# A change to a kernel

A Trainium2 kernel in raw Bass. Each change is traced through the code before it is run; then its result is given, and at the end why.

## The inputs

From the reference program:

~~~python
kernel_name = 'mk_adaln_attn_ffn_d1_seqx_r8_e2ea29'
~~~

The reference program's inputs, by name, type and shape:

~~~text
x: float32 [8, 128, 128]
fside_BxSxS_0: float32 [8, 128, 128]
itok_B_18_1004: int32 [8]
condB_tauraws: float32 [8]
cond_256: float32 [8, 32]
condB_bn2: float32 [8]
cond_1024: float32 [8, 128]
L0_cond_Wq: float32 [128, 128]
L0_cond_bq: float32 [128]
L0_cond_Wk: float32 [128, 128]
L0_cond_bk: float32 [128]
L0_cond_Wv: float32 [128, 128]
L0_cond_bv: float32 [128]
L0_cond_Wo: float32 [128, 128]
L0_cond_bo: float32 [128]
L0_cond_b_prev: float32 [1, 1, 128]
L0_cond_b_self: float32 [1, 1, 128]
L0_attn_wq: float32 [128, 128]
L0_attn_wkv: float32 [256, 128]
L0_attn_wo: float32 [128, 128]
L0_attn_gamma: float32 [128]
L0_attn_beta: float32 [128]
L0_cond2_tau_ctx: float32 []
L0_cond2_Wg: float32 [128, 256]
L0_cond2_bg: float32 [128]
L0_cond2_Wn1: float32 [32, 128]
L0_cond2_bn1: float32 [32]
L0_cond2_Wsoma: float32 [128, 128]
L0_cond2_bsoma: float32 [128]
L0_cond2_Wtemp: float32 [128, 128]
L0_cond2_btemp: float32 [128]
L0_cond2_Wout: float32 [128, 128]
L0_cond2_gamma: float32 [128]
L0_cond2_beta: float32 [128]
L0_ffn_W1: float32 [8, 128, 512]
L0_ffn_b1: float32 [8, 512]
L0_ffn_W2: float32 [8, 512, 128]
L0_ffn_b2: float32 [8, 128]
L0_ffn_Wr: float32 [128, 8]
L0_ffn_br: float32 [8]
~~~

## The kernel

This version passes the check below. Parts that the changes do not touch are left out, as marked.

~~~python
from contextlib import ExitStack
import concourse.bass as bass
from concourse import mybir
ALU = mybir.AluOpType
ACT = mybir.ActivationFunctionType
AX = mybir.AxisListType
F32 = mybir.dt.float32
BF16 = mybir.dt.bfloat16
I32 = mybir.dt.int32
U32 = mybir.dt.uint32
def fused_layer(nc, A, out):
    NB, T, D = A["x"].shape
    H = 16
    DH = D // H
    G = 4
    HALF = NB // 2
    HT = HALF * T
    NT = NB * T
# ... lines 19 to 28 left out
    with ctx:
        sb = lambda name, shape, dt=F32: ctx.enter_context(nc.sbuf_tensor("t_" + name, shape, dt))
        sem = lambda name: ctx.enter_context(nc.semaphore(name))
# ... lines 32 to 51 left out
        ecols = sb("ecols", [128, 8])
        EQ, EK, ES, EO, EWQ, EWK = range(6)
# ... lines 54 to 60 left out
        s2T = sb("s2T", [128, NT])
        qd = sb("qd", [128, NT])
        prodT = sb("prodT", [128, NT])
        Qv = sb("Qv", [128, G, NT])
        Ks = sb("Ks", [128, NT])
# ... lines 66 to 116 left out
        ctxT = s2T
        mod = sb("mod", [128, NB, ND])
        tempT = attnT
        somaT = qd
# ... lines 121 to 158 left out
        q_room = flat(Qv, "p g t -> p (g t)")
        w_room = flat(Qw, "p g t -> p (g t)")
        v_room = flat(v_pad, "p b h e -> p (b h e)")
        vw_room = flat(vw_pad, "p b h e -> p (b h e)")
        p_room = flat(P, "p n t -> p (n t)")
        cut3 = lambda room, at, n, m: room[:, at:at + n * m].rearrange("p (n m) -> p n m", n=n)
        NG = 4
        Gb = q_room[:, 0:NG * ND * D].rearrange("p (k d c) -> p k d c", k=NG, d=ND)
        gateT, h1T, oT = (v_room[:, i * NT:(i + 1) * NT] for i in range(3))
        h1T = h1T[0:NH1]
        o_raw = cut3(v_room, 3 * NT, NB, D)
        zs = cut3(p_room, 0, TILES, ROW)
        W1 = cut3(w_room, 0, NE, FF)
        W2 = W2_all[:]
        wgate = cut3(prodT[:], 0, NB, D)
        ys = cut3(vw_room, 0, TILES, D)
        hsT = cut3(vw_room, TILES * D, 2, FF)
        W1_tile = cut3(vw_room, TILES * D + 2 * FF, 2, FF)
        sel = cut3(Kw[:], 0, NB, T)
        xb = x_tok
        b_dram = dram("b_dram", (3, NE, D), BF16)
        z_dram = dram("z_dram", (TILES * 128, ROW))
        ps = [ctx.enter_context(nc.psum_tensor(f"ps{i}", [128, 512], F32)) for i in range(8)]
        NM = 3
        MAX_BANKS, SCORE_BANKS = ps[0:NM], ps[NM:2 * NM]
        ZS_CUTS = (0, 2, 7, TILES)
        zs_part = lambda i: sum(i >= c for c in ZS_CUTS[1:])
        UNITS = G * NB
        TICKS = UNITS // 2
        PD = 2
        GROUPS = (range(0, HALF), range(HALF, NB - 1), range(NB - 1, NB))
        LAG_SCORES, LAG_VALUES = 3, 4
        batch_at = lambda t, lag: (t - lag) // 2 if (t - lag) % 2 == 0 and 0 <= t - lag < TICKS else None
        evac_batch = lambda t: batch_at(t, LAG_VALUES + 1)
        norm_batch = lambda t: batch_at(t, LAG_VALUES + 2)
        HAND = (TICKS, TICKS + LAG_VALUES)
        WINDOW_AT = TICKS + 2
        window_batch = lambda t, lag: t - WINDOW_AT - lag if 0 <= t - WINDOW_AT - lag < NB else None
        TURNS = WINDOW_AT + NB + 2
# ... lines 198 to 207 stand in the diff
                order += [(f"pvtr_{b}", 6 + b % 2), (f"attnT_{b}", 6 + b % 2)]
            b = batch_at(t, LAG_VALUES)
            if b is not None:
                order += [(f"val_{b}", 6 + b % 2)]
            order += {7: [("vp_1", 6)], 9: [("ss_1", 7)], 11: [("wT", 6)], 13: [("bo", 7)], 15: [("wF", 6)]}.get(t, [])
            if t == HAND[0]:
                order += [("bw", 2), ("hq_0", 0), ("hk_0", 1), ("hv_0", 2)]
            if t == WINDOW_AT + 1:
                order += [("wO", 6)]
            if t == HAND[1]:
                order += [("hq_1", 6), ("hk_1", 7), ("hv_1", 6)]
            order += {HAND[1] + 2: [("wC1", 7)], HAND[1] + 3: [("wC2", 6)], HAND[1] + 4: [("wR", 7)],
                      FRONT_AT: [("x1T_0", 6)], FRONT_AT + 1: [("ctxT_0", 7), ("gate_0", 6)],
                      FRONT_AT + 2: [("h1_0", 7)]}.get(t, [])
            w = window_batch(t, 1)
            if w is not None:
                order += [(f"wval_{w}", 4 + w % 2)]
            w = window_batch(t, 2)
            if w is not None:
                order += [(f"y_{w}", 4 + w % 2)]
        later = ["mod_0", "x1T_1", "ctxT_1", "h1_1", "mod_1", "gate_1",
                 "tg_0", "o_0", "tg_1", "o_1", "tg_2", "oT_0", "o_2", "oT_1", "lg_0", "lg_1", "rank"]
        order += [(name, 6 + n % 2) for n, name in enumerate(later)]
        order += [("soma_0", 4), ("soma_1", 5)]
        job = {}
        served = [0] * 8
        for name, bank in order:
            job[name] = (bank, served[bank])
            served[bank] += 1
        bank_full = [sem(f"bank_full{i}") for i in range(8)]
        bank_read = [sem(f"bank_read{i}") for i in range(8)]
        bank_of = lambda name: ps[job[name][0]]
        def job_wait_free(eng, name):
            bank, n = job[name]
            if n:
                eng.wait_ge(bank_read[bank], n)
        def job_full(ins, name):
            ins.then_inc(bank_full[job[name][0]], 1)
# ... lines 246 to 249 left out
        def job_wait_read(eng, name):
            eng.wait_ge(bank_read[job[name][0]], job[name][1] + 1)
        ld_len, ld_wq, ld_wk, ld_wv = sem("ld_len"), sem("ld_wq"), sem("ld_wk"), sem("ld_wv")
        ld_s2 = [sem("ld_s2_0"), sem("ld_s2_1")]
# ... lines 254 to 258 left out
        consts_ready, mask_ready, pos_ready = sem("consts_ready"), sem("mask_ready"), sem("pos_ready")
# ... lines 260 to 263 left out
        qv_vector, qv_pool = sem("qv_vector"), sem("qv_pool")
# ... lines 265 to 268 left out
        dve_step, pool_step = sem("dve_step"), sem("pool_step")
# ... lines 270 to 299 left out
        piece = lambda buf, p: buf[..., PIECES[p][0] * T:(PIECES[p][-1] + 1) * T]
# ... lines 301 to 361 left out
        def _(pool):
# ... lines 363 to 368 left out
            pool.affine_select(ident[:], ident[:], pattern=[[1, 128]], compare_op=ALU.is_equal, fill=0.0,
                               base=0, channel_multiplier=-1).then_inc(consts_ready, 1)
# ... lines 371 to 379 left out
            def select_tokens(p):
                pool.wait_ge(valid_ready, 1)
                pool.wait_ge(consts_ready, 1)
# ... lines 383 to 385 left out
            def queries(p, gs):
                job_wait_read(pool, f"q_{p}")
                pool.wait_ge(colmask_ready, 1)
                for g in gs:
                    m = pool.tensor_scalar(piece(Qv[:, g, :], p), piece(qd, p), colmask[:, g:g + 1], None, ALU.mult)
                m.then_inc(qv_pool, 1)
# ... lines 392 to 400 left out
            queries(0, range(G - 1, G))
            zero_values(0)
            queries(1, range(G - 1, G))
            pool.wait_ge(consts_ready, 1)
            pool.tensor_copy(identb[:], ident[:]).then_inc(consts_ready, 1)
            count_values(0)
            select_tokens(2)
            queries(2, range(G - 2, G))
# ... lines 409 to 418 left out
            def between(b):
# ... lines 420 to 450 left out
                if b == 4:
                    pool.wait_ge(ld_g1, 32)
                    job_wait_full(pool, "trX_1")
# ... lines 454 to 482 left out
            def window_queries(half):
                job_wait_read(pool, f"hq_{half}")
                pool.tensor_scalar(cut(Qw[:, G - 1, :], half), cut(qd, half), colmask[:, G - 1:G], None,
# ... lines 486 to 492 left out
            job_wait_full(pool, "trS2_1")
# ... lines 494 to 520 left out
            job_wait_read(pool, "soma_1")
            cs = tokens_of(GROUPS[2])
            pool.tensor_tensor(gateT[:, cs], gateT[:, cs], somaT[:, cs], ALU.mult).then_inc(gated_soma_ready, 1)
            inverse_std(1, GROUPS[1])
            inverse_std(1, GROUPS[2])
            norm_z(0)
            norm_z(1)
            pool.wait_ge(slot_ready, 1)
            pool.wait_ge(gate_ready, 1)
            pool.wait_ge(z_ready, 2)
            pool.wait_ge(token_no, 1)
            pool.wait_ge(z_zeroed, 16)
            for b in range(NB):
                pool.indirect_dma_start(out=z_dram, out_offset=bass.IndirectOffsetOnAxis(slot[:, b:b + 1], 0),
                                        in_=rows[:, b, :], in_offset=None).then_inc(z_out, 16)
            for i in range(TILES):
                pool.wait_ge(y_read, i + 1)
                pool.indirect_dma_start(
                    out=out.rearrange("b s c -> (b s) c"),
                    out_offset=bass.IndirectOffsetOnAxis(zs[:, i, TOKEN:TOKEN + 1].bitcast(U32), 0),
                    in_=ys[:, i, :], in_offset=None, bounds_check=NT - 1, oob_is_err=False).then_inc(y_out, 16)
            pool.wait_ge(y_out, 16 * TILES)
        @block.tensor
        def _(pe):
            def transposes(name, src, count):
                job_wait_free(pe, name)
                for i in range(count):
                    m = pe.transpose(bank_of(name)[:, i * 128:(i + 1) * 128], src(i), ident[:])
                job_full(m, name)
            def dense(name, lhsT, rhs, cols_):
                job_wait_free(pe, name)
                job_full(pe.matmul(bank_of(name)[:, 0:cols_], lhsT, rhs, start=True, stop=True), name)
            def four_batches(name, half, lhsT, rhs, n):
                job_wait_free(pe, name)
                for i in range(HALF):
                    b = half * HALF + i
                    m = pe.matmul(bank_of(name)[:, i * n:(i + 1) * n], lhsT(b), rhs(b), start=True, stop=True)
                job_full(m, name)
# ... lines 559 to 565 stand in the diff
            def some_batches(name, batches, lhsT, rhs):
                job_wait_free(pe, name)
                for i, b in enumerate(batches):
# ... lines 569 to 574 stand in the diff
                pe.wait_ge(sel_ready, p + 1)
                pe.wait_ge(ld_x[p // 2], 16)
                some_batches(f"trX_{p}", PIECES[p], lambda b: x_tok[:, b, :], lambda b: sel[:, b, :])
            def input_biases():
                pe.wait_ge(ld_wq, 16)
                pe.wait_ge(ld_wk, 16)
                job_wait_read(pe, "rowsT")
                job_wait_free(pe, "bcols")
                bank = bank_of("bcols")
                pe.matmul(bank[:, EQ:EQ + 1], wqkv[:, 0, :], cols[:, BSELF:BSELF + 1], start=True, stop=True)
                pe.matmul(bank[:, EK:EK + 1], wqkv[:, 1, :], cols[:, BPREV:BPREV + 1], start=True, stop=True)
                job_full(pe.matmul(bank[:, ES:ES + 1], wqkv[:, 1, :], cols[:, BSELF:BSELF + 1], start=True, stop=True), "bcols")
            def project_q(p):
                job_wait_read(pe, f"trS2_{p}")
                dense(f"q_{p}", wqkv[:, 0, :], piece(s2T, p), len(PIECES[p]) * T)
            def project_k(p):
                job_wait_read(pe, f"trX_{p}")
                dense(f"k_{p}", wqkv[:, 1, :], piece(xT, p), len(PIECES[p]) * T)
            def project_self_k(half):
                job_wait_read(pe, f"trS2_{half + 1}")
                dense(f"ks_{half}", wqkv[:, 1, :], cut(s2T, half), HT)
            def project_self_v(half):
                pe.wait_ge(ld_wv, 16)
                four_batches(f"vs_{half}", half, tok(s2T), always(wqkv[:, 2, :]), D)
            def project_v(half):
                job_wait_read(pe, f"trX_{half + 1}")
                four_batches(f"vp_{half}", half, tok(xT), always(wqkv[:, 2, :]), D)
            def self_scores(half):
                job_wait_read(pe, f"ks_{half}")
                four_batches(f"ss_{half}", half, tok(prodT), always(headsum[:]), H)
            def row_scores_free(t):
                b = 2 * t // G
                p = piece_of(b)
                if 2 * t == PIECES[p][0] * G:
                    pe.wait_ge(qv_vector, p + 1)
                    pe.wait_ge(qv_pool, p + 1)
                    job_wait_read(pe, f"k_{p}")
                if t == 0:
                    for name in ("bcols", "q_0"):
                        job_wait_read(pe, name)
                if 2 * t + 1 >= NM:
# ... lines 616 to 625 stand in the diff
                b, s = u // G, strip(u % G)
                m = pe.matmul(MAX_BANKS[u % NM][:, g * T:(g + 1) * T], Qv[s, g, b * T:(b + 1) * T],
                              Ks[s, b * T:(b + 1) * T], start=True, stop=True)
                if g == G - 1:
                    m.then_inc(max_full, 1)
            def score(u, g):
                b, s = u // G, strip(u % G)
                pe.matmul(SCORE_BANKS[u % NM][:, g * T:(g + 1) * T], Ks[s, b * T:(b + 1) * T],
                          Qv[s, g, b * T:(b + 1) * T], start=(g == 0), stop=False)
            def both_scores(t):
                first, second = t < TICKS, 0 <= t - LAG_SCORES < TICKS
                if first:
                    row_scores_free(t)
                if second:
                    scores_free(t - LAG_SCORES)
                for g in range(G):
                    for i in range(2):
                        if first:
                            row_score(2 * t + i, g)
                        if second:
                            score(2 * (t - LAG_SCORES) + i, g)
            def scores_shifted(t):
                if t == 0:
                    pe.wait_ge(consts_ready, 2)
                pe.wait_ge(negm_ready, t + 1)
                for u in (2 * t, 2 * t + 1):
                    b, j = u // G, u % G
                    for g in range(G):
                        h = G * j + g
                        m = pe.matmul(SCORE_BANKS[u % NM][:, g * T:(g + 1) * T], negm[:, b, h:h + 1].broadcast_to([128, 128]),
                                      identb[:], start=False, stop=(g == G - 1))
                    m.then_inc(scores_full, 1)
            def values(t):
                b = 2 * t // G
                pe.wait_ge(scores_read, 2 * t + 2)
                if t % 2 == 0:
                    job_wait_free(pe, f"val_{b}")
                    if b % HALF == 0:
# ... lines 664 to 687 left out
            def window_biases():
# ... lines 689 to 692 left out
                added = ecols[:, EO:EO + 1]
# ... lines 694 to 773 left out
                transposes(f"x1T_{half}", lambda i: x1[:, half * HALF + i, :], HALF)
            def context(half):
                if half == 0:
                    pe.wait_ge(ema_ready, 1)
                by_batch(f"ctxT_{half}", half, [lambda b: x1[:, b, :]], [ema[:, 0, :]], T)
            def hidden(half):
                if half == 0:
                    job_wait_read(pe, "wC1")
                    job_wait_read(pe, "wC2")
                job_wait_read(pe, f"x1T_{half}")
                name = f"h1_{half}"
                job_wait_free(pe, name)
                job_full(pe.matmul(bank_of(name)[0:NH1, :], wn1T[:], cut(x1T, half), start=True, stop=True), name)
            def input_gate(half):
                if half == 0:
                    job_wait_read(pe, "wC1")
                job_wait_read(pe, f"ctxT_{half}")
                by_batch(f"gate_{half}", half, [tok(x1T), tok(ctxT)], [wC[:, 0, :], wC[:, 1, :]], D)
            def modulation(half):
                job_wait_read(pe, f"h1_{half}")
                by_batch(f"mod_{half}", half, [tok(h1T)], [wn2T[:]], ND)
            def soma(half):
                job_wait_read(pe, f"y_{NB - 2 + half}")
                dense(f"soma_{half}", wC[:, 2, :], cut(x1T, half), HT)
            def traces(b):
                pe.wait_ge(blend_vector, b + 1)
                pe.wait_ge(blend_pool, b + 1)
                if b == 0:
                    pe.wait_ge(window_read, UNITS)
                group = [b in batches for batches in GROUPS].index(True)
                i = b - GROUPS[group][0]
                for d in range(ND):
                    m = pe.matmul(ps[group][:, i * T:(i + 1) * T], Gb[:, b % NG, d, :],
                                  ema[:, 1 + d, :], start=(d == 0), stop=(d == ND - 1))
                m.then_inc(blend_used, 1)
            def gate_of(group):
                pe.wait_ge(traces_read, group + 1)
                cs = tokens_of(GROUPS[group])
                dense(f"tg_{group}", wC[:, 3, :], tempT[:, cs], cs.stop - cs.start)
# ... lines 813 to 828 stand in the diff
                if b is not None:
# ... lines 830 to 843 stand in the diff
                if t == 4:
                    project_self_k(1)
                if t == 5:
                    project_self_v(1)
                if 0 <= t - LAG_SCORES < TICKS:
                    scores_shifted(t - LAG_SCORES)
                if 0 <= t - LAG_VALUES < TICKS:
                    values(t - LAG_VALUES)
                if t == 7:
                    project_v(1)
                if t == 9:
                    self_scores(1)
                if t == 11:
                    weights_transposed()
                if t == 13:
                    output_biases()
                if t == 15:
                    weights_product()
                if b is not None:
                    pe.wait_ge(attn_ready, b + 1)
                    transposes(f"attnT_{b}", lambda k: attn[:, b % 2, :], 1)
                w = window_batch(t, 0)
                if w is not None:
                    window_scores(w)
                if t == HAND[0]:
                    window_biases()
                    project_window(0)
                    project_window_v(0)
                if t == WINDOW_AT + 1:
                    weights_window_out()
                if t == HAND[1]:
                    project_window(1)
                    project_window_v(1)
                if t == HAND[1] + 2:
                    trace_weights()
                if t == HAND[1] + 3:
                    small_weights()
                if t == HAND[1] + 4:
                    router_job()
# ... lines 883 to 968 left out
                              start=True, stop=False)
                    for c in range(FC):
                        m = pe.matmul(o, hsT[:, n % 2, c * 128:(c + 1) * 128],
                                      W2[:, bass.ds(e, 1), c, :].rearrange("p a f -> p (a f)"), start=False,
                                      stop=(c == FC - 1))
                    m.then_inc(y_full, 1)
        @block.scalar
        def _(act):
            col = lambda a: a.rearrange("(p o) -> p o", o=1)
            act.dma_start(len_i[:], A["itok_B_18_1004"].partition_broadcast(128)).then_inc(ld_len, 16)
            act.dma_start(wqkv[:, 0, :], A["L0_cond_Wq"]).then_inc(ld_wq, 16)
            flat_row = lambda a: a.rearrange("(o c) -> o c", o=1)
            for i, a in ((BQ, flat_row(A["L0_cond_bq"])), (BK, flat_row(A["L0_cond_bk"])),
                         (BPREV, A["L0_cond_b_prev"].rearrange("a b c -> (a b) c")),
                         (BSELF, A["L0_cond_b_self"].rearrange("a b c -> (a b) c"))):
                act.dma_start(bias_rows[i:i + 1, :], a).then_inc(ld_rows, 16)
            def evac(name, dst, bias=None, rows=128):
                add = {} if bias is None else {"bias": bias}
                job_wait_full(act, name)
                fn = ACT.Copy if bias is None else ACT.Identity
                job_read(act.activation(dst, bank_of(name)[0:rows, 0:dst.shape[-1]], fn, **add), name)
            def self_values(half):
                name = f"vs_{half}"
                job_wait_full(act, name)
                job_read(act.activation(v_self[:, batches_of(half), :].rearrange("p b (d h) -> p b h d", h=H),
                                        bank_of(name)[:, :].rearrange("p (b h d) -> p b h d", b=HALF, d=DH), ACT.Copy), name)
            def values_masked(half):
                name = f"vp_{half}"
                job_wait_full(act, name)
                act.wait_ge(vpad_zero, half + 1)
                for b in range(half * HALF, half * HALF + HALF):
                    src = bank_of(name)[:, (b % HALF) * D:(b % HALF + 1) * D].rearrange("p (h d) -> p h d", d=DH)
                    for odd in range(2):
                        m = act.activation(v_pad[:, b, odd:H:2, 16 * odd:16 * odd + DH], src[:, odd:H:2, :], ACT.Copy,
                                           scale=valid[:, b:b + 1])
                job_read(m, name)
            def queries(buf, half, g, done):
                m = act.activation(buf[:, g, half * HT:half * HT + HT], cut(qd, half), ACT.Copy, scale=colmask[:, g:g + 1])
# ... lines 1007 to 1018 stand in the diff
            def values_evac(b):
                if b >= 2:
                    job_wait_full(act, f"pvtr_{b - 2}")
                job_wait_full(act, f"val_{b}")
                job_read(act.copy(pv_sb[:, b % 2, :], bank_of(f"val_{b}")[:, 0:2 * T]), f"val_{b}")
            def window_weights(w):
                for j in range(G):
                    act.wait_ge(window_full, G * w + j + 1)
                    if w >= 2 and j == 0:
                        job_wait_full(act, f"wval_{w - 2}")
                    act.activation(P[:, (G * w + j) % NP, :], ps[j][:, :], ACT.Sigmoid, scale=SCALE).then_inc(window_read, 1)
            def window_projections(half):
                if half == 0:
                    job_wait_read(act, "bw")
                evac(f"hq_{half}", cut(qd, half), ecols[:, EWQ:EWQ + 1])
                evac(f"hk_{half}", cut(Kw, half), ecols[:, EWK:EWK + 1])
                job_wait_read(act, f"hq_{half}")
                queries(Qw, half, G - 2, qw_scalar)
            def gelu(name, buf, rows, bias, half):
                job_wait_full(act, name)
                job_read(act.activation(cut(buf, half), bank_of(name)[0:rows, :], ACT.Gelu,
                                        bias=cols[0:rows, bias:bias + 1]), name)
            def gate_sigmoid(half):
                bs = batches_of(half)
                job_wait_read(act, f"gate_{half}")
                act.activation(wgate[:, bs, :], wgate[:, bs, :], ACT.Sigmoid).then_inc(gate_sig, 1)
            def mod_sigmoid(half):
                bs = batches_of(half)
                job_wait_read(act, f"mod_{half}")
                act.activation(mod[:, bs, :], mod[:, bs, :], ACT.Sigmoid).then_inc(mod_sig, 1)
# ... lines 1049 to 1061 stand in the diff
                    evac("q_2", piece(qd, 2), ecols[:, EQ:EQ + 1])
                if t == 3:
                    evac("k_2", piece(Ks, 2), ecols[:, EK:EK + 1])
                if 0 <= t - LAG_SCORES < TICKS:
                    weights_of(2 * (t - LAG_SCORES))
                    weights_of(2 * (t - LAG_SCORES) + 1)
                if t == 5:
                    self_values(1)
                if t == 7:
                    values_masked(1)
                b = evac_batch(t)
                if b is not None:
                    values_evac(b)
                if t == EMA_AT:
                    act.wait_ge(tau_ready, 1)
                    act.wait_ge(diff_ready, 1)
                d = t - EMA_AT
                if 0 <= d <= ND:
                    m = act.activation(ema[:, d, :], diff[:], ACT.Exp, scale=tau2[:, d:d + 1])
                    if d == ND:
                        m.then_inc(ema_exp, 1)
                if t == EMA_AT + 4:
                    act.wait_ge(blend_sub, 1)
                    act.activation(blend[:], blend[:], ACT.Exp).then_inc(blend_exp, 1)
                if t >= 2 and t % 2 == 0 and t // 2 - 1 < NB:
                    b = t // 2 - 1
                    act.wait_ge(sshift_ready, b + 1)
                    if b == 0:
                        act.wait_ge(valid_ready, 2)
                    act.activation(w_self[:, b, :], sshift[:, b, :], ACT.Exp, scale=self_scale[:, b:b + 1]).then_inc(wself_ready, 1)
                b = norm_batch(t)
                if b is not None:
                    job_wait_full(act, f"attnT_{b}")
                    job_read(act.copy(attnT[:, b * T:(b + 1) * T], bank_of(f"attnT_{b}")[:, 0:T]), f"attnT_{b}")
                w = window_batch(t, 0)
                if w is not None:
                    window_weights(w)
                if t == HAND[0]:
                    window_projections(0)
                if t == HAND[1]:
                    window_projections(1)
                if t == FRONT_AT:
                    act.wait_ge(ld_c, 16 * 11)
                    evac("x1T_0", cut(x1T, 0))
                if t == FRONT_AT + 1:
                    evac("ctxT_0", cut(ctxT, 0))
# ... lines 1108 to 1110 left out
            evac("x1T_1", cut(x1T, 1))
            evac("ctxT_1", cut(ctxT, 1))
# ... lines 1113 to 1141 left out
            evac("oT_0", cut(oT, 0))
# ... lines 1143 to 1149 left out
            evac("oT_1", cut(oT, 1))
# ... lines 1151 to 1163 left out
        def _(dve):
            counts = {}
            def link(ins, s=dve_step):
                counts[id(s)] = counts.get(id(s), 0) + 1
                ins.then_inc(s, 1)
                dve.wait_ge(s, counts[id(s)])
            def link_job(ins, name):
                job_read(ins, name)
                job_wait_read(dve, name)
            def evac_transposes(name, dst):
                job_wait_full(dve, name)
                job_read(dve.tensor_copy(dst, bank_of(name)[:, 0:dst.shape[-1]]), name)
            dve.wait_ge(pos_ready, 2)
            dve.wait_ge(ld_len, 16)
            link(dve.tensor_copy(len_f[:], len_i[:]))
            link(dve.tensor_scalar(valid[:], len_f[:], pidx[:, 0:1], None, ALU.is_gt), valid_ready)
            def select_token_0(p):
                for b in PIECES[p]:
                    m = dve.scalar_tensor_tensor(sel[0:1, b, :], pos_row[:], len_f[0:1, b:b + 1], sel[0:1, b, :],
                                                 ALU.is_ge, ALU.add)
                m.then_inc(sel_ready, 1)
            def queries(buf, of, name, gs, done):
                job_wait_read(dve, name)
                for g in gs:
                    m = dve.tensor_scalar(of(buf[:, g, :]), of(qd), colmask[:, g:g + 1], None, ALU.mult)
                m.then_inc(done, 1)
            dve.wait_ge(consts_ready, 1)
            for b in PIECES[0]:
                m = dve.tensor_scalar(sel[:, b, :], ident[:], valid[:, b:b + 1], None, ALU.mult)
            link(m)
            select_token_0(0)
            job_wait_full(dve, "rowsT")
            job_read(dve.tensor_copy(cols[:, 0:NROWS], bank_of("rowsT")[:, 0:NROWS]), "rowsT")
            dve.wait_ge(mask_ready, 1)
            dve.tensor_reduce(colmask[:], headsum[:].rearrange("p (j g) -> p g j", g=G), AX.X, ALU.add).then_inc(colmask_ready, 1)
            job_wait_read(dve, "rowsT")
            job_wait_full(dve, "bcols")
            dve.tensor_tensor(ecols[:, EQ:EK + 1], bank_of("bcols")[:, EQ:EK + 1], cols[:, BQ:BK + 1], ALU.add)
            job_read(dve.tensor_tensor(ecols[:, ES:ES + 1], bank_of("bcols")[:, ES:ES + 1], cols[:, BK:BK + 1], ALU.add), "bcols")
            evac_transposes("trX_0", piece(xT, 0))
# ... lines 1204 to 1213 stand in the diff
                job_wait_full(dve, name)
                job_wait_read(dve, f"q_{half + 1}")
                job_read(dve.scalar_tensor_tensor(cut(prodT, half), bank_of(name)[:, :], ecols[:, ES:ES + 1], cut(qd, half),
                                                  ALU.add, ALU.mult), name)
            def self_sums(half):
                name = f"ss_{half}"
                job_wait_full(dve, name)
                job_read(dve.tensor_scalar(nself[:, batches_of(half), :].rearrange("p b h -> p (b h)"),
                                           bank_of(name)[:, 0:HALF * H], -1.0, None, ALU.mult), name)
            def row_max(t):
                dve.wait_ge(max_full, 2 * t + 2)
                for u in (2 * t, 2 * t + 1):
                    b, j = u // G, u % G
                    dve.tensor_reduce(mx[:, b, G * j:G * j + G], MAX_BANKS[u % NM][:, :].rearrange("p (g t) -> p g t", g=G),
                                      AX.X, ALU.max).then_inc(max_read, 1)
            def shift(t):
                b = 2 * t // G
                hs = slice(2 * t % G * G, 2 * t % G * G + 2 * G)
                if b % HALF == 0:
                    job_wait_read(dve, f"ss_{half_of(b)}")
                dve.wait_ge(max_read, 2 * t + 2)
                dve.scalar_tensor_tensor(negm[:, b, hs], mx[:, b, hs], -1.0, nself[:, b, hs], ALU.mult, ALU.min).then_inc(negm_ready, 1)
                if t % 2 == 1:
                    dve.wait_ge(negm_ready, t + 1)
                    dve.tensor_tensor(sshift[:, b, :], negm[:, b, :], nself[:, b, :], ALU.subtract).then_inc(sshift_ready, 1)
            def normalise(b):
                name = f"pvtr_{b}"
                k = b % 2
                pvt = bank_of(name)[:, 0:H * 16].rearrange("p (h e) -> p e h", e=16)
                dh = lambda ap: ap.rearrange("p (d h) -> p d h", h=H)
                dve.wait_ge(wself_ready, b + 1)
                dve.wait_ge(wv_ready, b + 1)
                job_wait_full(dve, name)
                link(dve.tensor_tensor(den[:, k, :], pvt[:, DH, :], w_self[:, b, :], ALU.add))
                dve.reciprocal(rden[:, k, :], den[:, k, :]).then_inc(rden_ready, 1)
                link_job(dve.tensor_tensor(dh(wv[:, k, :]), pvt[:, 0:DH, :], dh(wv[:, k, :]), ALU.add), name)
                dve.wait_ge(rden_ready, b + 1)
                dve.tensor_tensor(dh(attn[:, k, :]), dh(wv[:, k, :]), bc_mid(rden[:, k, :], DH), ALU.mult).then_inc(attn_ready, 1)
# ... lines 1252 to 1264 left out
            def output_biases():
# ... lines 1266 to 1268 left out
                job_read(dve.tensor_tensor(ecols[:, EO:EO + 1], bank[:, D:D + 1], cols[:, BO:BO + 1], ALU.add), "bo")
# ... lines 1270 to 1272 left out
            def window_biases():
# ... lines 1274 to 1276 left out
                job_read(dve.tensor_copy(ecols[:, EWQ:EWK + 1], bank[:, D:D + 2]), "bw")
# ... lines 1278 to 1311 left out
                link(dve.scalar_tensor_tensor(x1[:, b, :], x1[:, b, :], mv[:, b, 0:1], gamma1[:], ALU.subtract, ALU.mult))
                dve.scalar_tensor_tensor(x1[:, b, :], x1[:, b, :], rstd[:, b:b + 1], xb[:, b, :], ALU.mult, ALU.add)\
                    .then_inc(x1_ready, 1)
            def gate_sums(half):
                name = f"gate_{half}"
                bs = batches_of(half)
                job_wait_full(dve, name)
                job_read(dve.tensor_tensor(wgate[:, bs, :], bank_of(name)[:, :].rearrange("p (b c) -> p b c", b=HALF),
                                           bc_mid(bg_bc[:], HALF), ALU.add), name)
            def mod_sums(half):
                bs = batches_of(half)
                name = f"mod_{half}"
                job_wait_full(dve, name)
                job_read(dve.tensor_tensor(mod[:, bs, :], bank_of(name)[:, 0:HALF * ND].rearrange("p (b c) -> p b c", b=HALF),
                                           bc_mid(bn2_bc[:], HALF), ALU.add), name)
            def gated_inputs(half):
                bs = batches_of(half)
                dve.wait_ge(gate_sig, half + 1)
                dve.tensor_tensor(wgate[:, bs, :], wgate[:, bs, :], x1[:, bs, :], ALU.mult).then_inc(gated_ready, 1)
            def modulate(half):
                bs = batches_of(half)
                dve.wait_ge(mod_sig, half + 1)
                dve.tensor_scalar(mod[:, bs, :], mod[:, bs, :], 0.5, None, ALU.add).then_inc(mod_ready, 1)
            def blended(b):
                if b % HALF == 0:
                    dve.wait_ge(gated_ready, half_of(b) + 1)
                    dve.wait_ge(mod_ready, half_of(b) + 1)
                if b >= NG:
                    dve.wait_ge(blend_used, b - NG + 1)
                for d in range(ND - PD):
                    m = dve.scalar_tensor_tensor(Gb[:, b % NG, d, :], wgate[:, b, :], mod[:, b, d:d + 1],
                                                 blend[:, d, :], ALU.mult, ALU.mult)
                m.then_inc(blend_vector, 1)
            def gated_soma(group):
                cs = tokens_of(GROUPS[group])
                job_wait_read(dve, f"tg_{group}")
                job_wait_read(dve, f"soma_{half_of(GROUPS[group][0])}")
                dve.tensor_tensor(gateT[:, cs], gateT[:, cs], somaT[:, cs], ALU.mult).then_inc(gated_soma_ready, 1)
            for t in range(TURNS):
# ... lines 1351 to 1356 stand in the diff
                    decays()
                    dve.wait_ge(sel_diag, 2)
# ... lines 1359 to 1366 stand in the diff
                if t == 4:
# ... lines 1368 to 1375 stand in the diff
                if t == 9:
                    self_sums(1)
                    shift(8)
                if t == 11:
                    weights_in()
                if t == 13:
                    output_biases()
                if t == 15:
                    weights_product()
                if 2 <= t < TICKS and t != 8:
                    shift(t)
                if t == HAND[0]:
                    window_biases()
                    queries(Qw, lambda a: cut(a, 0), "hq_0", range(G - 2), qw_vector)
                    window_v(0)
                if t == HAND[0] + 1:
                    dve.wait_ge(ld_c, 16 * 11)
                    dve.tensor_scalar(wr_g[:], wr[:], gb2[:, 0:1], None, ALU.mult).then_inc(wrg_ready, 1)
                    dve.wait_ge(blend_sum, 1)
                    dve.reciprocal(bl_small[:], bl_small[:]).then_inc(blend_inv, 1)
                if t == WINDOW_AT + 1:
                    job_wait_full(dve, "wO")
                    job_read(dve.tensor_copy(woT[:], bank_of("wO")[:, 0:D]), "wO")
                if t == HAND[1]:
                    queries(Qw, lambda a: cut(a, 1), "hq_1", range(G - 2), qw_vector)
                    window_v(1)
                if t == HAND[1] + 2:
                    job_wait_full(dve, "wC1")
                    job_read(dve.tensor_copy(wC[:, 0:4, :].rearrange("p g c -> p (g c)"), bank_of("wC1")[:, :]), "wC1")
                if t == HAND[1] + 3:
                    job_wait_full(dve, "wC2")
                    bank = bank_of("wC2")
                    dve.tensor_copy(wC[:, 4, :], bank[:, 0:128])
                    dve.tensor_copy(wn1T[:], bank[:, 128:128 + NH1])
                    dve.tensor_copy(wn2T[:], bank[0:NH1, 160:160 + ND])
                    job_read(dve.tensor_copy(b1T[:].rearrange("p e c -> p (e c)"), bank[:, 256:256 + NE * FC]), "wC2")
                if t == HAND[1] + 4:
                    job_wait_full(dve, "wR")
                    dve.tensor_tensor(br_bc[:], bank_of("wR")[:, NE:2 * NE], br_bc[:], ALU.add)
# ... lines 1415 to 1522 left out
~~~

## The check

Each version is built for the chip and then run in the instruction-level simulator with its race detector on. The run must end, and the outputs must be finite and agree with the reference within bounds. A version can fail by a data race, a semaphore race, a deadlock, NaN or inf, wrong values, a read of memory that it has not written, or a refusal by the build. The simulator fills memory that was never written with NaN and refuses most reads of bytes that still belong to an earlier tile.

## Change 1, to the kernel above

~~~diff
--- before.py
+++ after.py
@@ -198,10 +198,10 @@
         FRONT_AT = WINDOW_AT + HALF + 3
         PIECES = (range(0, 2), range(2, HALF), range(HALF, NB))
         piece_of = lambda b: [b in batches for batches in PIECES].index(True)
-        order = [("rowsT", 0), ("trS2_0", 6), ("bcols", 0), ("trS2_1", 6), ("q_0", 1), ("trX_0", 7), ("k_0", 3),
-                 ("q_1", 5), ("trX_1", 7), ("k_1", 4)]
-        order += [("ks_0", 5), ("trS2_2", 6), ("vs_0", 3), ("trX_2", 7), ("ss_0", 5), ("vp_0", 4), ("q_2", 6),
-                  ("k_2", 7), ("ks_1", 7), ("vs_1", 7)]
+        order = [("trS2_0", 6), ("rowsT", 0), ("trX_0", 7), ("bcols", 0), ("q_0", 1), ("k_0", 3), ("trS2_1", 6),
+                 ("trX_1", 7)]
+        order += [("q_1", 5), ("ks_0", 4), ("k_1", 3), ("vs_0", 5), ("trS2_2", 6), ("ss_0", 4), ("vp_0", 3),
+                  ("trX_2", 7), ("q_2", 6), ("k_2", 7), ("ks_1", 7), ("vs_1", 7)]
         for t in range(TURNS):
             b = norm_batch(t)
             if b is not None:
@@ -559,7 +559,6 @@
             tok = lambda src: lambda b: src[:, b * T:(b + 1) * T]
             always = lambda ap: lambda b: ap
             def bias_columns():
-                pe.wait_ge(consts_ready, 1)
                 pe.wait_ge(ld_rows, 16 * NROWS)
                 job_wait_free(pe, "rowsT")
                 job_full(pe.transpose(bank_of("rowsT")[:, 0:NROWS], bias_rows[:], ident[0:NROWS, 0:NROWS]), "rowsT")
@@ -569,6 +568,8 @@
                     m = pe.matmul(bank_of(name)[:, i * T:(i + 1) * T], lhsT(b), rhs(b), start=True, stop=True)
                 job_full(m, name)
             def transpose_self(p):
+                if p == 0:
+                    pe.wait_ge(consts_ready, 1)
                 pe.wait_ge(ld_s2[p // 2], 16)
                 transposes(f"trS2_{p}", lambda i: s2_tok[:, PIECES[p][i], :], len(PIECES[p]))
             def transpose_keys(p):
@@ -616,10 +617,10 @@
                     pe.wait_ge(max_read, 2 * t + 2 - NM)
             def scores_free(t):
                 if t == 0:
-                    for name in ("vs_0", "vp_0"):
+                    for name in ("vp_0", "ss_0"):
                         job_wait_read(pe, name)
                 if t == 1:
-                    job_wait_read(pe, "ss_0")
+                    job_wait_read(pe, "vs_0")
                 if 2 * t + 1 >= NM:
                     pe.wait_ge(scores_read, 2 * t + 2 - NM)
             def row_score(u, g):
@@ -813,16 +814,14 @@
             def output_of(group):
                 pe.wait_ge(gated_soma_ready, group + 1)
                 by_batch(f"o_{group}", None, [tok(gateT)], [wC[:, 4, :]], D, GROUPS[group])
+            transpose_self(0)
             bias_columns()
-            transpose_self(0)
+            transpose_keys(0)
             input_biases()
+            project_q(0)
+            project_k(0)
             transpose_self(1)
-            project_q(0)
-            transpose_keys(0)
-            project_k(0)
-            project_q(1)
             transpose_keys(1)
-            project_k(1)
             for t in range(TURNS):
                 both_scores(t)
                 b = norm_batch(t)
@@ -830,14 +829,16 @@
                     job_wait_read(pe, f"val_{b}")
                     transposes(f"pvtr_{b}", lambda k: pv_sb[:, b % 2, k * 128:(k + 1) * 128], 2)
                 if t == 0:
+                    project_q(1)
                     project_self_k(0)
+                if t == 1:
+                    project_k(1)
+                    project_self_v(0)
                     transpose_self(2)
-                if t == 1:
-                    project_self_v(0)
-                    transpose_keys(2)
                 if t == 2:
                     self_scores(0)
                     project_v(0)
+                    transpose_keys(2)
                     project_q(2)
                 if t == 3:
                     project_k(2)
@@ -1007,12 +1008,10 @@
                 if done is not None:
                     m.then_inc(done, 1)
             evac("trS2_0", piece(s2T, 0))
-            evac("trS2_1", piece(s2T, 1))
             job_wait_read(act, "bcols")
             evac("q_0", piece(qd, 0), ecols[:, EQ:EQ + 1])
             evac("k_0", piece(Ks, 0), ecols[:, EK:EK + 1])
-            evac("q_1", piece(qd, 1), ecols[:, EQ:EQ + 1])
-            evac("k_1", piece(Ks, 1), ecols[:, EK:EK + 1])
+            evac("trS2_1", piece(s2T, 1))
             def weights_of(u):
                 act.wait_ge(scores_full, u + 1)
                 act.activation(P[:, u % NP, :], SCORE_BANKS[u % NM][:, :], ACT.Exp, scale=SCALE).then_inc(scores_read, 1)
@@ -1049,13 +1048,15 @@
             EMA_AT = LAG_SCORES + 3
             for t in range(TURNS):
                 if t == 0:
-                    evac("trS2_2", piece(s2T, 2))
+                    evac("q_1", piece(qd, 1), ecols[:, EQ:EQ + 1])
                     act.wait_ge(tau_abs, 1)
                     act.activation(tau2[:], tau2[:], ACT.Exp, scale=-1.0).then_inc(tau_exp, 1)
                     act.wait_ge(tau_exp, 1)
                     act.activation(tau2[:], tau2[:], ACT.Ln, bias=1.0).then_inc(tau_exp, 1)
                 if t == 1:
+                    evac("k_1", piece(Ks, 1), ecols[:, EK:EK + 1])
                     self_values(0)
+                    evac("trS2_2", piece(s2T, 2))
                 if t == 2:
                     act.wait_ge(valid_ready, 1)
                     values_masked(0)
@@ -1204,10 +1205,9 @@
             dve.wait_ge(sel_diag, 1)
             select_token_0(1)
             dve.wait_ge(colmask_ready, 1)
+            job_wait_read(dve, "bcols")
             queries(Qv, lambda a: piece(a, 0), "q_0", range(G - 1), qv_vector)
             evac_transposes("trX_1", piece(xT, 1))
-            job_wait_read(dve, "bcols")
-            queries(Qv, lambda a: piece(a, 1), "q_1", range(G - 1), qv_vector)
             dve.tensor_scalar(self_scale[:], len_f[:], 0.5, SCALE, ALU.is_gt, ALU.mult).then_inc(valid_ready, 1)
             def self_products(half):
                 name = f"ks_{half}"
@@ -1351,6 +1351,8 @@
                 b = norm_batch(t)
                 if b is not None:
                     normalise(b)
+                if t == 5:
+                    self_products(1)
                 if t < TICKS:
                     row_max(t)
                 if t == 0:
@@ -1359,8 +1361,9 @@
                     select_token_0(2)
                 if t == 1:
                     self_products(0)
+                    queries(Qv, lambda a: piece(a, 1), "q_1", range(G - 1), qv_vector)
+                if t == 2:
                     evac_transposes("trX_2", piece(xT, 2))
-                if t == 2:
                     self_sums(0)
                     shift(0)
                     shift(1)
@@ -1368,8 +1371,6 @@
                     queries(Qv, lambda a: piece(a, 2), "q_2", range(G - 2), qv_vector)
                     dve.wait_ge(tau_exp, 2)
                     link(dve.scalar_tensor_tensor(tau2[:], tau[:], -1.0, tau2[:], ALU.mult, ALU.subtract), tau_ready)
-                if t == 5:
-                    self_products(1)
                 if t == 7:
                     dve.wait_ge(ld_blend, 16)
                     dve.tensor_reduce(bl_small[:], blend[:].rearrange("p d c -> p c d"), AX.X, ALU.max).then_inc(blend_max, 1)
~~~

### Trace

1. The hunks, in diff order:
 - `order`: reshuffled. Bank 3 serves k_0, k_1, vp_0; bank 4 ks_0, ss_0; bank 5 q_1, vs_0; bank 6 trS2_0/1/2, q_2; bank 7 trX_0/1/2, k_2, ks_1, vs_1; bank 0 rowsT, bcols; bank 1 q_0.
 - `bias_columns` loses the `consts_ready` wait, and `transpose_self(0)` gains it.
 - `scores_free`: vp_0 and ss_0 at t=0, vs_0 at t=1.
 - PE prologue and the loop's t=0, 1, 2: q_1, k_1, trS2_2 and trX_2 move.
 - ACT prologue: trS2_1 goes after k_0; q_1 moves to t=0, k_1 and trS2_2 to t=1.
 - DVE: the bcols wait comes earlier; queries of piece 1 move to t=1, trX_2 to t=2, and self_products(1) ahead of row_max(5).

2. Does the PE issue follow each bank's served numbers? PE issues trS2_0, rowsT, trX_0, bcols, q_0, k_0, trS2_1, trX_1. Trip 0 adds q_1, ks_0. Trip 1 adds k_1, vs_0, trS2_2. Trip 2 adds ss_0, vp_0, trX_2, q_2. Trip 3 adds k_2, trip 4 ks_1, trip 5 vs_1. Per bank this gives 3: k_0, k_1, vp_0; 4: ks_0, ss_0; 5: q_1, vs_0; 6: trS2_0, 1, 2, q_2; 7: trX_0, 1, 2, k_2, ks_1, vs_1. All match. val_0 at t=4 follows q_2 on bank 6, as the later loop appends it.

3. Do the readers take the jobs in the same order? ACT reads trS2_0, q_0, k_0, trS2_1, q_1, k_1, vs_0, trS2_2, vp_0, q_2. Banks 3, 5 and 6 are then read by ACT alone, in serving order. Bank 4 (ks_0 at t=1, ss_0 at t=2) is DVE alone. Bank 7 mixes them: DVE reads trX_0, trX_1, trX_2, then ACT k_2, DVE ks_1, ACT vs_1. Each later job's fill waits `bank_read[7]` at its index (k_2 waits 3, ks_1 4, vs_1 5), so its reader cannot increment first. No count can be met by a different increment.

4. Could a score matmul overwrite or collide with a pending job? Unit 0 uses bank 3, unit 1 bank 4, unit 2 bank 5, unit 3 bank 3. `scores_free(0)` waits vp_0 (`bank_read[3]` ≥ 3) and ss_0 (`bank_read[4]` ≥ 2), the last jobs on those banks. `scores_free(1)` waits vs_0 (`bank_read[5]` ≥ 2), the last on bank 5, and `scores_read` ≥ 1 for unit 3. Row scores use banks 0, 1, 2; `row_scores_free(0)` waits bcols (`bank_read[0]` ≥ 2) and q_0 (`bank_read[1]` ≥ 1). The PSUM page of the Trainium skill makes two engines on one bank and quadrant a hardware error; every handover here passes through a read count.

5. The removed constant wait. rowsT reads `ident`; PE runs `transpose_self(0)` first, whose `p == 0` arm waits `consts_ready` ≥ 1. Later PE instructions inherit it. `bias_rows` keeps its `ld_rows` wait. Closed.

6. Does the prologue jam? PE's trX_0 needs `sel_ready` ≥ 1, which DVE posts in `select_token_0(0)` before waiting rowsT. rowsT was issued before trX_0, so DVE then reads it. bcols waits that read, and DVE reads bcols, then trX_0. k_0 waits the trX_0 read, q_0 the trS2_0 read. ACT waits bcols, reads q_0 and k_0, then trS2_1, issued next by PE. trX_1 needs `sel_ready` ≥ 2, posted by DVE after trX_0, subject to `sel_diag` ≥ 1. The Pool call for piece 1 is in left-out lines; the printed calls begin later with `queries(0, ...)`. DVE queries(0) needs only q_0. No circle shows.

7. Trip 0 is the tightest place. DVE waits `sel_diag` ≥ 2 at t=0, Pool runs `select_tokens(2)` after `queries(1, ...)`, and that now waits a q_1 issued inside the loop. Can q_1 wait on DVE's later work? PE's both_scores(0) needs `qv_vector` ≥ 1, `qv_pool` ≥ 1, k_0, bcols and q_0, all posted before DVE trip 0. Then q_1 fills unused bank 5 after the trS2_1 read, and ACT reads it as its first act at t=0, ahead of `tau_abs`. Pool proceeds and `sel_diag` reaches 2. `count_values(0)` has no printed body, but it stood before `select_tokens(2)` already. If it needed vp_0, the old code would have hung too: vp_0 followed self_scores(0), which needs DVE trip 1.

8. Trips 1 and 2. PE at t=1 waits `max_read` ≥ 1, from row_max(0), before DVE's `sel_diag` wait. k_1 needs the trX_1 read (DVE, before the loop) and k_0 read; vs_0 needs the q_1 read; trS2_2 needs trS2_1. DVE row_max(1) waits `max_full` ≥ 4, satisfied by both_scores(1). self_products(0) waits ks_0 and the q_1 read. At t=2 PE waits `max_read` ≥ 3, then ss_0 waits ks_0, vp_0 waits k_1 (`bank_read[3]` ≥ 2), trX_2 waits `sel_ready` ≥ 3 (DVE trip 0) and trX_1, q_2 waits trS2_2. DVE row_max(2) needs `max_full` ≥ 6, already served before these. Then it evacuates trX_2 and sums ss_0, both of which PE issues in that trip. ACT reads vp_0, so both_scores(3) can start, and shift(0) supplies `negm_ready` ≥ 1.

9. Are the moved operands written first? ks_0 and vs_0 read `cut(s2T, 0)`, pieces 0 and 1; the trS2_1 read count 2 covers both. vp_0 reads xT pieces 0 and 1, covered by the trX_1 read in `project_v(0)`. prodT half 0 reads qd pieces 0 and 1: q_1 is waited, q_0 was waited by the earlier queries. `ecols` ES is covered by DVE's bcols wait, now earlier. q_1 and k_1 biases follow ACT's bcols wait.

10. When is piece 1 of Qv and Ks first read? PIECES[1] starts at batch 2, so 2t = 8 and t=4: PE waits `qv_vector` ≥ 2, `qv_pool` ≥ 2 and k_1 (`bank_read[3]` ≥ 2). DVE posts the second `qv_vector` at t=1, Pool its own after q_1. Piece 2 is first read at t=8, waiting 3; DVE queries(2) at t=4 keeps post order 1, 2, 3.

11. self_products(1) at t=5 now precedes row_max(5). Its ks_1 is issued by PE at t=4 after k_2 is read by ACT at t=3. PE both_scores(5) needs `max_read` ≥ 9, and row_max(4) gave 10. vs_1 then waits the ks_1 read, which DVE now gives sooner. ss_1 at t=9 is far behind. The last trips, t ≥ 9, keep their code.

12. No fault is found. The riskiest access is the Pool and DVE dependence on q_1 during trip 0, closed by `evac("q_1", ...)` standing first in ACT's trip and by both_scores(0) needing only prologue results. The forecast is a clean run; the left-out Pool bodies carry the remaining doubt.

Verdict before the run: it passes the check (chance of passing: 92 in 100).

### Result

The version passed the check. It also gave the right result on a Trainium2 chip.

## Why change 1 passed

A near version failed with a data race:

~~~text
RaceCondition: Single-core race (core 0)
READ(t_ident) without proper synchronization with prior op WRITE(t_ident) which is Pool instruction #7, but this READ is only synchronized with Pool instructions through #4.
Prior Instruction I-107 :  PL TensorScalarAffineSelect wait:S[pool_step]>=1 out=[dt.float32@t_ident_set:[[128, 128], [1, 128]]] in=[R[Pool_zero], dt.float32@t_ident_set:[[128, 128], [1, 128]]] base=0 pattern=[[1, 128]] channel_multiplier=-1 compare_op=AluOpType.is_equal fill_value=nan  update:S[consts_ready]++1
[cut]
~~~

From that version to this one:

~~~diff
--- before.py
+++ after.py
@@ -560,5 +560,4 @@
             always = lambda ap: lambda b: ap
             def bias_columns():
-                pe.wait_ge(consts_ready, 1)
                 pe.wait_ge(ld_rows, 16 * NROWS)
                 job_wait_free(pe, "rowsT")
@@ -570,4 +569,6 @@
                 job_full(m, name)
             def transpose_self(p):
+                if p == 0:
+                    pe.wait_ge(consts_ready, 1)
                 pe.wait_ge(ld_s2[p // 2], 16)
                 transposes(f"trS2_{p}", lambda i: s2_tok[:, PIECES[p][i], :], len(PIECES[p]))
~~~

The easiest place to break was the first PE job. The change starts PE with `transpose_self(0)` ahead of `bias_columns()`, and both read `ident`. In the kernel before the change, `bias_columns` ran first and its `pe.wait_ge(consts_ready, 1)` covered every later PE read.

With the order swapped, the wait has to move too. Here `transpose_self` has `if p == 0:` followed by `pe.wait_ge(consts_ready, 1)`, before the `ident[:]` operand is used. `bias_columns` then comes later on the same queue and needs no wait of its own.

The near version kept the wait in `bias_columns`. Its first transposes waited only on `ld_s2`, a load count, and on a bank that had served nothing. The message reports a READ of `t_ident` synchronized only through Pool #4, against the WRITE by Pool #7, I-107. That write is the `affine_select` that increments `consts_ready`. The message does not print the reading instruction; likely it is a trS2_0 transpose. The rule, a read must be synchronized with another engine's earlier write of the same bytes, here by the wait for `consts_ready`, comes from the message and the code.

The reshuffled banks hold as well: PE issue order matches the served counts, and `scores_free` waits vp_0, ss_0 and vs_0. This version gave the right result on the chip; the near version on a chip is not run.

The trace in hindsight. The forecast was right, and step 5 decided it: the moved `consts_ready` wait stands before the first `ident` read. Step 12 ranked the q_1 dependence as riskiest.

Step 4 is false in "the last jobs on those banks" and "the last on bank 5": `wval_{w}` later uses banks 4 and 5, and soma_0 and soma_1 use 4 and 5. They are the last jobs there before the scores.

Step 6 is false in "DVE queries(0) needs only q_0": DVE also waits `colmask_ready` ≥ 1 and the bcols read just before.

Steps 6 and 7 rested on left-out Pool bodies for `sel_diag` and `count_values(0)`. The clean run settles that no deadlock arises there in the simulator, and the chip run ended too.

To carry over. When a change reorders the first jobs on an engine queue, check that a wait which once covered later readers by standing first still precedes the new first reader of the same buffer.
